# A change to a kernel

A Trainium2 kernel in raw Bass. Each change is traced through the code before it is run; then its result is given, and at the end why.

## The inputs

From the reference program:

~~~python
kernel_name = 'mk_perceiver_d1_seqx_r2_73cd9f'
~~~

The reference program's inputs, by name, type and shape:

~~~text
x: float32 [64, 32, 512]
ctx_1024: float32 [64, 257, 512]
mask_BxS2_if0: int32 [64, 257]
L0_xattn_Wk: float32 [512, 512]
L0_xattn_bk: float32 [512]
L0_xattn_Wv: float32 [512, 512]
L0_xattn_bv: float32 [512]
L0_xattn_Wq: float32 [512, 512]
L0_xattn_bq: float32 [512]
L0_xattn_Woff: float32 [80, 512]
L0_xattn_boff: float32 [80]
L0_xattn_Wo: float32 [512, 512]
L0_xattn_bo: float32 [512]
L0_attn_Wq: float32 [512, 512]
L0_attn_Wk: float32 [512, 512]
L0_attn_Wv: float32 [512, 512]
L0_attn_Wlr: float32 [512, 32]
L0_attn_Wo: float32 [512, 512]
L0_attn_conv_q: float32 [512, 4]
L0_attn_conv_k: float32 [512, 4]
L0_attn_conv_v: float32 [512, 4]
L0_attn_W_in_init: float32 [1, 4, 16, 32]
L0_attn_W_out_init: float32 [1, 4, 16, 32]
L0_ffn_gate_w: float32 [8, 512]
L0_ffn_expert_w: float32 [8, 512, 512]
~~~

## The kernel

This version passes the check below. Parts that the changes do not touch are left out, as marked.

~~~python
from contextlib import ExitStack
import numpy as np
import concourse.bass as bass
from concourse import mybir
F32 = mybir.dt.float32
I32 = mybir.dt.int32
ALU = mybir.AluOpType
ACT = mybir.ActivationFunctionType
AX = mybir.AxisListType.X
P = 128
B, L, D = 64, 32, 512
M = 257
H, HD = 16, 32
NK = 5
KC = D // P
HQ = P // HD
BG = 8
# ... lines 18 to 23 left out
TAIL, HEAD = 8, 36
W = TAIL + HEAD
PAIRS = BG // 2
# ... lines 27 to 31 left out
CREF = CMC + M
CQ = CREF + 2 * NK
# ... lines 34 to 36 left out
def shape_constants():
# ... lines 38 to 48 left out
    left = -NK // 2
    c[:, CREF:CREF + 2 * NK] = np.tile(np.arange(left, NK + left), 2)[None, :]
# ... lines 51 to 55 left out
    def __init__(self, sem, per=1):
        self.sem, self.per = sem, per
        self.base = 32 if per == 16 else per + 1
    def at(self, i, j):
        return i * self.per + j + self.base
class Round:
    def __init__(self, i, p):
        self.i, self.p, self.r = i, p, 2 * i + p
    def next(self):
        return Round(self.i + self.p, 1 - self.p)
def rounds(eng, n, emit):
    with eng.Fori(0, n // 2 - 1) as i:
        emit(Round(i, 0), False)
        emit(Round(i, 1), False)
    emit(Round(n // 2 - 1, 0), False)
    emit(Round(n // 2 - 1, 1), True)
class Chain:
    def __init__(self, eng, count, i, settle=None):
        self.eng, self.count, self.i, self.n, self.settle = eng, count, i, 0, settle
    def link(self, instruction):
        self.n += 1
        instruction.then_inc(self.count.sem, 1)
        self.eng.wait_ge(self.count.sem, self.count.at(self.i, self.n))
        if self.settle:
            self.settle(self.eng)
    def close(self):
        assert self.n == self.count.per, (self.n, self.count.per)
def bc(ap, axis, n):
    shape = list(ap.shape)
    return ap.unsqueeze(axis).broadcast_to(shape[:axis] + [n] + shape[axis:])
# ... lines 86 to 88 left out
def layer_norm(nc, m, chain, x, h, stats, mv, rstd, var, std, tiles):
    for t in range(tiles):
        chain.link(nc.vector.bn_stats(stats[:, t, :], x[:, t, :]))
    m.settle(chain.eng)
    for t in range(tiles):
        last = nc.vector.bn_aggr(mv[:, t, :], stats[:, t, :])
    last.then_inc(var.sem, 1)
    chain.eng.wait_ge(std.sem, std.at(chain.i, 1))
    chain.link(nc.vector.reciprocal(rstd[:, 0:tiles], rstd[:, 0:tiles]))
    last = None
    for t in range(tiles):
        last = nc.vector.tensor_scalar(h[:, t, :], x[:, t, :], mv[:, t, 0:1], rstd[:, t:t + 1],
                                       ALU.subtract, ALU.mult)
# ... lines 102 to 126 left out
        last = max(x for x in range(len(self.names)) if x % self.banks == n)
        sem, value = self.used(i, self.names[last])
        return sem, value - self.read[self.reader[self.names[last]]].per
class Mem:
# ... lines 131 to 133 left out
    def sb(self, name, shape, dt=F32):
        return self.ctx.enter_context(self.nc.sbuf_tensor(f"{self.tag}_{name}", shape, dt))
    def ps(self, name, shape, dt=F32):
        return self.ctx.enter_context(self.nc.psum_tensor(f"{self.tag}_psum_{name}", shape, dt))
    def count(self, name, per=1):
        self.counts.append(Count(self.ctx.enter_context(self.nc.semaphore(f"{self.tag}_sem_{name}")), per))
        return self.counts[-1]
    def start(self, eng):
        for c in self.counts:
            eng.sem_inc(c.sem, c.base)
    def settle(self, eng):
        if self.passed is None:
            self.passed = self.ctx.enter_context(self.nc.semaphore(f"{self.tag}_sem_passed"))
        eng.sem_inc(self.passed, 1)
def project_phase(nc, a, k):
    with ExitStack() as ctx:
# ... lines 150 to 154 left out
        off = m.sb("off", [P, TT, H * NK])
        stats, mv, rstd = m.sb("st", [P, TT, 6]), m.sb("mv", [P, TT, 2]), m.sb("rs", [P, TT])
        Wq, bq = m.sb("Wq", [P, KC, D]), m.sb("bq", [P, KC])
        Woff, boff = m.sb("Woff", [P, KC, H * NK]), m.sb("boff", [P, H * NK])
        mask_i, mask_f = m.sb("mi", [B, M], I32), m.sb("mf", [B, M])
        length, length_all = m.sb("len", [B, 1]), m.sb("lena", [P, 2, B])
        wide = [m.sb(f"wide{j}", [P, B // 2, KC, 2 * NK]) for j in range(4)]
        bad = m.sb("bad", [P, 1])
        ps_t, ps_q, ps_o = m.ps("t", [P, TT, D]), m.ps("q", [P, KC, GT]), m.ps("o", [P, TT, H * NK])
# ... lines 164 to 171 left out
        link, olink = m.count("link", LN_LINKS), m.count("olink")
# ... lines 173 to 177 left out
        def _(sp):
# ... lines 179 to 181 left out
            load(Round(0, 0))
# ... lines 183 to 188 left out
            rounds(sp, NG, lambda t, last: None if last else load(t.next()))
            for name, w in k["weights"].items():
                src = a[name].partition_broadcast(P) if len(a[name].shape) == 1 else a[name]
                sp.dma_start(w[:], src).then_inc(w_in.sem, 16)
            sp.wait_ge(w_in.sem, w_in.at(0, 16 * (1 + len(k["weights"]))))
# ... lines 194 to 197 left out
        def _(dve):
            def norm(t):
                chain = Chain(dve, link, t.r)
                dve.wait_ge(x_in[t.p].sem, x_in[t.p].at(t.i, 16))
                dve.wait_ge(tr_done.sem, tr_done.at(t.r, 0))
                layer_norm(nc, m, chain, xs[t.p], h, stats, mv, rstd, var, std, TT).then_inc(h_done.sem, 1)
            def offsets(t, chain):
                dve.wait_ge(o_done.sem, o_done.at(t.r, 1))
                dve.wait_ge(off_done.sem, off_done.at(t.r, 0))
                chain.link(nc.vector.tensor_tensor(off[:], ps_o[:], bc(boff[:], 1, TT), ALU.add))
                for b in range(P // L):
                    for hq in range(HQ):
                        src = off[b * L:(b + 1) * L].rearrange("p t (g h k) -> p t g h k", g=KC, h=HQ)[:, :, :, hq, :]
                        dst = k["ix"][hq * L:(hq + 1) * L, bass.ds(t.r * PAIRS, PAIRS)].rearrange(
# ... lines 212 to 214 left out
            def group(t, last):
                if not last:
                    norm(t.next())
                offsets(t, Chain(dve, olink, t.r))
            norm(Round(0, 0))
            dve.wait_ge(wq_in.sem, wq_in.at(0, 5 * 16))
            rounds(dve, NG, group)
            step = Chain(dve, plink, 0)
            step.link(nc.vector.tensor_copy(mask_f[:], mask_i[:]))
            step.link(nc.vector.tensor_scalar(mask_f[:], mask_f[:], -1.0, 1.0, ALU.mult, ALU.add))
            step.link(nc.vector.tensor_reduce(length[:], mask_f[:], AX, ALU.add))
# ... lines 226 to 230 left out
            for j, full in enumerate((n_, rn)):
                pairs = bc(length_all[:, j, :], 2, NK).rearrange("p (u v) k -> p u v k", v=2)
# ... lines 233 to 238 left out
            step.link(nc.vector.tensor_tensor(ix.rearrange("p u g v -> p (u g) v"), ix.rearrange("p u g v -> p (u g) v"),
                                              bc(k["const"][:, CREF:CREF + 2 * NK], 1, B // 2 * KC), ALU.add))
            ix, t0, t1, n_, rn = (v.rearrange(flat) for v in (ix, t0, t1, n_, rn))
            step.link(nc.vector.tensor_scalar(ix, ix, k["const"][:, CQ:CQ + 1], None, ALU.add))
            step.link(nc.vector.tensor_tensor(t0, ix, rn, ALU.mult))
            step.link(nc.vector.tensor_scalar(t0, t0, MAGIC, None, ALU.add))
            step.link(nc.vector.tensor_scalar(t0, t0, -MAGIC, None, ALU.add))
            step.link(nc.vector.tensor_tensor(t0, t0, n_, ALU.mult))
            step.link(nc.vector.tensor_tensor(ix, ix, t0, ALU.subtract))
            step.link(nc.vector.tensor_tensor(t0, ix, n_, ALU.mult))
            step.link(nc.vector.tensor_scalar(t0, t0, 0.0, None, ALU.is_lt))
            step.link(nc.vector.tensor_tensor(t0, t0, n_, ALU.mult))
            step.link(nc.vector.tensor_tensor(ix, ix, t0, ALU.add))
            step.link(nc.vector.tensor_scalar(ix, ix, 1.0 / (M - 1), 2.0, ALU.mult, ALU.mult))
            step.link(nc.vector.tensor_scalar(ix, ix, -1.0, 1.0, ALU.add, ALU.add))
            step.link(nc.vector.tensor_scalar(ix, ix, float(M), -1.0, ALU.mult, ALU.add))
            step.link(nc.vector.tensor_scalar(ix, ix, 0.5, None, ALU.mult))
            step.link(nc.vector.tensor_scalar(t0, ix, float(HEAD - 1), None, ALU.is_ge))
            step.link(nc.vector.tensor_scalar(t1, ix, float(M - TAIL), None, ALU.is_lt))
            step.link(nc.vector.tensor_tensor(t0, t0, t1, ALU.mult))
            nc.vector.tensor_reduce(bad[:, 0:1], t0, AX, ALU.max).then_inc(bad_done.sem, 1)
            dve.wait_ge(bad_ps.sem, bad_ps.at(0, 1))
            nc.vector.tensor_copy(k["flag"], ps_l[0:1, 256:257]).then_inc(flag_done.sem, 1)
        @block.tensor
        def _(pe):
            def transposes(t):
                pe.wait_ge(h_done.sem, h_done.at(t.r, 1))
                pe.wait_ge(hT_done.sem, hT_done.at(t.r, 0))
                for j in range(TT):
                    for c in range(KC):
                        last = nc.tensor.transpose(ps_t[:, j, c * P:(c + 1) * P], h[:, j, c * P:(c + 1) * P], k["ident"])
                last.then_inc(tr_done.sem, 1)
            def group(t, last):
                if not last:
                    transposes(t.next())
                pe.wait_ge(hT_done.sem, hT_done.at(t.r, TT))
                pe.wait_ge(qT_done.sem, qT_done.at(t.r, 0))
                for e in range(KC):
                    for c in range(KC):
                        mm = nc.tensor.matmul(ps_q[:, e, :], Wq[:, c, e * P:(e + 1) * P], hT[t.p][:, c, :],
                                              start=(c == 0), stop=(c == KC - 1))
                mm.then_inc(q_done.sem, 1)
                pe.wait_ge(qT_done.sem, qT_done.at(t.r, KC))
                pe.wait_ge(off_done.sem, off_done.at(t.r, 0))
                for j in range(TT):
                    for c in range(KC):
                        mm = nc.tensor.matmul(ps_o[:, j, :], QT[t.p][:, c, j * P:(j + 1) * P], Woff[:, c, :],
                                              start=(c == 0), stop=(c == KC - 1))
                mm.then_inc(o_done.sem, 1)
            pe.wait_ge(w_in.sem, w_in.at(0, 16))
            transposes(Round(0, 0))
            pe.wait_ge(wq_in.sem, wq_in.at(0, 5 * 16))
            rounds(pe, NG, group)
            pe.wait_ge(len_in.sem, len_in.at(0, 1))
            nc.tensor.matmul(ps_l[:, 0:B], length[:].broadcast_to([B, P]), k["const"][0:B, CI:CI + B],
                             start=True, stop=True).then_inc(len_ps.sem, 1)
            pe.wait_ge(bad_done.sem, bad_done.at(0, 1))
            nc.tensor.matmul(ps_l[0:1, 256:257], bad[:, 0:1], k["ones"], start=True, stop=True).then_inc(bad_ps.sem, 1)
        @block.scalar
        def _(act):
            def turned(t):
                act_deviation(nc, act, t.r, mv, rstd[:], var, std)
                act.wait_ge(tr_done.sem, tr_done.at(t.r, 1))
                act.wait_ge(q_done.sem, q_done.at(t.r - 1, 0))
                for j in range(TT):
                    nc.scalar.activation(hT[t.p][:, :, j * P:(j + 1) * P], ps_t[:, j, :].rearrange("p (c n) -> p c n", c=KC),
                                         ACT.Copy).then_inc(hT_done.sem, 1)
            def group(t, last):
                if not last:
                    turned(t.next())
                act.wait_ge(q_done.sem, q_done.at(t.r, 1))
                act.wait_ge(q_out[t.p].sem, q_out[t.p].at(t.i, 0))
                act.wait_ge(o_done.sem, o_done.at(t.r - 1, 0))
                for e in range(KC):
                    nc.scalar.activation(QT[t.p][:, e, :], ps_q[:, e, :], ACT.Identity,
                                         bias=bq[:, e:e + 1]).then_inc(qT_done.sem, 1)
                act.wait_ge(qT_done.sem, qT_done.at(t.r, KC))
                act.dma_start(a["q_scr"][bass.ds(t.r, 1)].rearrange("o p k t -> (o p) k t"), QT[t.p][:]).then_inc(q_out[t.p].sem, 16)
            act.wait_ge(wq_in.sem, wq_in.at(0, 5 * 16))
            turned(Round(0, 0))
            rounds(act, NG, group)
            for q in q_out:
                act.wait_ge(q.sem, q.at(NG // 2, 0))
class Interpolation:
    def __init__(self, m, nu, wr, ring, stride):
# ... lines 324 to 331 stand in the diff
    def act_abs(self, nc, r):
        return nc.scalar.activation(self.tent[r][:], self.tent[r][:], ACT.Abs)
    def act_tent(self, nc, r):
        return nc.scalar.activation(self.tent[r][:], self.tent[r][:], ACT.Relu, bias=1.0, scale=-1.0)
    def dve_scores(self, nc, chain, r, S):
        v = "p (u k) m -> p u k m"
        chain.link(nc.vector.tensor_tensor(self.prod[:].rearrange(v, k=NK), self.tent[r][:].rearrange(v, k=NK),
                                           bc(S, 2, NK), ALU.mult))
        chain.link(nc.vector.tensor_reduce(self.s[:].rearrange("p u k -> p (u k)"), self.prod[:], AX, ALU.add))
        chain.link(nc.vector.tensor_reduce(self.top[:], self.s[:], AX, ALU.max))
        return nc.vector.tensor_tensor(self.s[:], self.s[:], bc(self.top[:], 2, NK), ALU.subtract)
    def act_exp(self, nc):
        return nc.scalar.activation(self.e[:], self.s[:], ACT.Exp, scale=0.5 * ATT_SCALE)
    def dve_softmax(self, nc, chain):
        chain.link(nc.vector.tensor_reduce(self.tot[:], self.e[:], AX, ALU.add))
# ... lines 347 to 356 stand in the diff
        return self.dve_sum(nc)
    DVE_LINKS = 3 + 4
def attend_window_phase(nc, a, k):
    U = 2 * KC
    with ExitStack() as ctx:
        m = Mem(nc, ctx, "aw")
        two = range(2)
        craw = m.sb("craw", [P, KC, W * BG])
        cw = [m.sb(f"c{p}", [P, KC, BG, 64]) for p in two]
        Qblk = [m.sb(f"Qb{p}", [P, KC, BG, P]) for p in two]
        KT, V = [m.sb(f"K{p}", [P, KC, BG, W]) for p in two], [m.sb(f"V{p}", [P, PAIRS, D]) for p in two]
        AT, cT = m.sb("AT", [P, KC, P]), [m.sb(f"cT{p}", [P, KC, GT]) for p in two]
        Wk, Wv, bk, bv = (k["weights"][n] for n in ("xWk", "xWv", "xbk", "xbv"))
        ip = Interpolation(m, U, W, 2, 64)
        ps_kv, ps_s = m.ps("kv", [P, 2, 512]), m.ps("s", [P, 2, 512])
        ps_at, ps_av = m.ps("at", [P, KC, P]), m.ps("av", [P, 2, KC, P])
        c_in = m.count("c_in", 16)
        q_in = [m.count(f"q_in{p}", 16 * HQ) for p in two]
        c_out = [m.count(f"c_out{p}", 16) for p in two]
        zero, cw_done = m.count("zero"), m.count("cw")
        k_ps, k_cp = m.count("k_ps", KC), m.count("k_cp", KC)
        v_ps, v_cp = m.count("v_ps", PAIRS), m.count("v_cp", PAIRS)
        s_ps = m.count("s_ps", PAIRS)
        diff, ab, tent = m.count("diff", PAIRS), m.count("ab", PAIRS), m.count("tent", PAIRS)
        sc_done, ex_done = m.count("sc", PAIRS), m.count("ex", PAIRS)
        wt_done, wp_done = m.count("wt", PAIRS), m.count("wp", PAIRS)
# ... lines 383 to 389 stand in the diff
            sp.wait_ge(zero.sem, zero.at(0, 5))
            def load(t, last):
                sp.wait_ge(cw_done.sem, cw_done.at(t.r, 0))
                sp.dma_start(craw[:], a["ctx"][bass.ds(t.r, 1), :, :, 0:W * BG].rearrange("o p c w -> (o p) c w")).then_inc(c_in.sem, 16)
                sp.wait_ge(s_ps.sem, s_ps.at(t.r - 1, 0))
                for hq in range(HQ):
                    rows = slice(hq * HD, (hq + 1) * HD)
                    sp.dma_start(Qblk[t.p][rows, :, :, hq * L:(hq + 1) * L],
                                 a["q_scr"][bass.ds(t.r, 1), rows].rearrange("o p k (b q) -> (o p) k b q", q=L)
                                 ).then_inc(q_in[t.p].sem, 16)
            rounds(sp, NG, load)
        @block.gpsimd
        def _(pool):
            m.start(pool)
            for buf in (*cw, *Qblk, ip.A):
                nc.gpsimd.memset(buf[:], 0.0).then_inc(zero.sem, 1)
            pool.wait_ge(zero.sem, zero.at(0, 5))
            def reorder(t):
                pool.wait_ge(c_in.sem, c_in.at(t.r, 16))
                pool.wait_ge(v_ps.sem, v_ps.at(t.r - 1, 0))
# ... lines 410 to 431 stand in the diff
            def values(t, j):
# ... lines 433 to 457 stand in the diff
            def keys(t, e):
                pe.wait_ge(v_cp.sem, v_cp.at(t.r, 0))
                pe.wait_ge(k_cp.sem, k_cp.at(t.r, max(e - 1, 0)))
                for c in range(KC):
                    mm = nc.tensor.matmul(ps_kv[:, e % 2, 0:W * BG], Wk[:, c, e * P:(e + 1) * P], cw[t.p][:, c, :, 0:W],
                                          start=(c == 0), stop=(c == KC - 1))
                mm.then_inc(k_ps.sem, 1)
            def values(t, j):
                if j < 2:
                    pe.wait_ge(k_cp.sem, k_cp.at(t.r, KC - 1 + j))
                else:
                    pe.wait_ge(v_cp.sem, v_cp.at(t.r, j - 1))
                for c in range(KC):
                    rows = cw[t.p][:, c, 2 * j:2 * j + 2, :].rearrange("p b m -> p (b m)")
                    mm = nc.tensor.matmul(ps_kv[:, j % 2, :], rows, Wv[:, c, :], start=(c == 0), stop=(c == KC - 1))
                mm.then_inc(v_ps.sem, 1)
            def project(t):
                pe.wait_ge(cw_done.sem, cw_done.at(t.r, 1))
                for e in range(KC):
                    keys(t, e)
                for j in range(PAIRS):
                    values(t, j)
            def scores(t, j):
                if j == 0:
                    pe.wait_ge(q_in[t.p].sem, q_in[t.p].at(t.i, 16 * HQ))
                pe.wait_ge(k_cp.sem, k_cp.at(t.r, KC))
                pe.wait_ge(sc_done.sem, sc_done.at(t.r, j - 1))
                for u in range(U):
                    b, g = 2 * j + u % 2, u // 2
                    mm = nc.tensor.matmul(ps_s[:, j % 2, u * W:(u + 1) * W], Qblk[t.p][:, g, b, :], KT[t.p][:, g, b, :],
                                          start=True, stop=True)
                mm.then_inc(s_ps.sem, 1)
            def context(t, j):
                pe.wait_ge(A_done.sem, A_done.at(t.r, j + 1))
                pe.wait_ge(at_cp.sem, at_cp.at(t.r, j))
                for g in range(KC):
                    mm = nc.tensor.transpose(ps_at[:, g, :], ip.A[:, 2 * g:2 * g + 2, :].rearrange("p b m -> p (b m)"),
                                             k["ident"])
                mm.then_inc(at_ps.sem, 1)
                pe.wait_ge(at_cp.sem, at_cp.at(t.r, j + 1))
                pe.wait_ge(v_cp.sem, v_cp.at(t.r, PAIRS))
                pe.wait_ge(av_cp.sem, av_cp.at(t.r, j))
                for u in range(U):
                    b, g = u % 2, u // 2
                    rows = slice(b * 64, b * 64 + W)
                    mm = nc.tensor.matmul(ps_av[:, b, g, :], V[t.p][rows, j, g * P:(g + 1) * P], AT[rows, g, :],
                                          start=True, stop=True)
                mm.then_inc(av_ps.sem, 1)
            def group(t, last):
                n = t.next()
                for j in range(PAIRS):
                    if j + 1 < PAIRS:
                        scores(t, j + 1)
                    if not last:
                        if j == 0:
                            pe.wait_ge(cw_done.sem, cw_done.at(n.r, 1))
                            keys(n, 0)
                            keys(n, 1)
                        elif j == 1:
                            keys(n, 2)
                            keys(n, 3)
                            values(n, 0)
                        elif j == 2:
# ... lines 521 to 528 stand in the diff
            scores(Round(0, 0), 0)
            rounds(pe, NG, group)
        @block.scalar
        def _(act):
            def keys(t, e):
                act.wait_ge(k_ps.sem, k_ps.at(t.r, e + 1))
                act.wait_ge(s_ps.sem, s_ps.at(t.r - 1, 0))
                nc.scalar.activation(KT[t.p][:, e], ps_kv[:, e % 2, 0:W * BG].rearrange("p (b m) -> p b m", b=BG),
                                     ACT.Identity, bias=bk[:, e:e + 1]).then_inc(k_cp.sem, 1)
            def tents(t, j):
                act.wait_ge(diff.sem, diff.at(t.r, j + 1))
# ... lines 540 to 560 stand in the diff
                    for hq in range(HQ):
                        rows = slice(hq * HD, (hq + 1) * HD)
                        mm = nc.scalar.activation(
                            cT[t.p][rows].rearrange("p c (q b) -> p b c q", b=BG)[:, 2 * j:2 * j + 2],
                            ps_av[rows, :, :, hq * L:(hq + 1) * L], ACT.Copy)
                    mm.then_inc(av_cp.sem, 1)
                act.wait_ge(av_cp.sem, av_cp.at(t.r, PAIRS))
                act.dma_start(a["c_scr"][bass.ds(t.r, 1)].rearrange("o p k t -> (o p) k t"), cT[t.p][:]).then_inc(c_out[t.p].sem, 16)
# ... lines 569 to 574 stand in the diff
def attend_all_phase(nc, a, k):
    MT = [(0, P), (P, P), (2 * P, M - 2 * P)]
    with ExitStack() as ctx:
        m = Mem(nc, ctx, "aa")
        craw, cb = m.sb("craw", [P, KC, M * BG]), m.sb("cb", [P, KC, M])
        Q, Qblk = m.sb("Q", [P, KC, GT]), m.sb("Qb", [P, KC, P])
        KT, V = m.sb("K", [P, KC, M]), m.sb("V", [P, len(MT), D])
        AT, cT = m.sb("AT", [P, len(MT), P]), m.sb("cT", [P, KC, GT])
        Wk, Wv, bk, bv = (k["weights"][n] for n in ("xWk", "xWv", "xbk", "xbv"))
        ip = Interpolation(m, 1, M, 1, M)
        ps, ps_at, ps_av = m.ps("big", [P, KC, 512]), m.ps("at", [P, len(MT), P]), m.ps("av", [P, 512])
        c_in, q_in, c_out = m.count("c_in", 16), m.count("q_in", 16), m.count("c_out", 16)
        zero, cb_done, qb_done = m.count("zero"), m.count("cb"), m.count("qb")
        k_ps, k_cp, v_ps, v_cp, s_ps = m.count("kp"), m.count("kc"), m.count("vp"), m.count("vc"), m.count("sp")
        diff, ab, tent = m.count("diff", KC), m.count("ab", KC), m.count("tent", KC)
        sc_done, ex_done, A_done = m.count("sc", KC), m.count("ex", KC), m.count("A", KC)
        at_ps, at_cp, av_ps, av_cp = m.count("atp", KC), m.count("atc", KC), m.count("avp", KC), m.count("avc", KC)
        link, plink = m.count("link", KC * ip.DVE_LINKS), m.count("plink", HQ)
        block = ctx.enter_context(nc.Block())
        @block.sync
        def _(sp):
            with sp.Fori(0, NG) as i:
                sp.wait_ge(av_cp.sem, av_cp.at(i * BG, 0))
                sp.dma_start(craw[:], a["ctx"][bass.ds(i, 1)].rearrange("o p c w -> (o p) c w")).then_inc(c_in.sem, 16)
                sp.dma_start(Q[:], a["q_scr"][bass.ds(i, 1)].rearrange("o p k t -> (o p) k t")).then_inc(q_in.sem, 16)
                sp.wait_ge(av_cp.sem, av_cp.at(i * BG + BG, 0))
                sp.dma_start(a["c_scr"][bass.ds(i, 1)].rearrange("o p k t -> (o p) k t"), cT[:]).then_inc(c_out.sem, 16)
            sp.wait_ge(c_out.sem, c_out.at(NG, 0))
        @block.gpsimd
        def _(pool):
            m.start(pool)
            nc.gpsimd.memset(Qblk[:], 0.0).then_inc(zero.sem, 1)
            pool.wait_ge(zero.sem, zero.at(0, 1))
            with pool.Fori(0, NG) as i:
                pool.wait_ge(q_in.sem, q_in.at(i, 16))
                m.settle(pool)
                with pool.Fori(0, PAIRS) as u:
                    for v in range(2):
                        r = i * BG + u * 2 + v
                        pool.wait_ge(s_ps.sem, s_ps.at(r, 0))
                        m.settle(pool)
                        steps = Chain(pool, plink, r, m.settle)
                        for hq in range(HQ):
                            rows = slice(hq * HD, hq * HD + HD)
                            steps.link(nc.gpsimd.tensor_copy(Qblk[rows, :, hq * L:(hq + 1) * L],
                                                             Q[rows, :, bass.ds(u * 2 * L + v * L, L)]))
                        pool.sem_inc(qb_done.sem, 1)
                        for g in range(KC):
                            pool.wait_ge(A_done.sem, A_done.at(r, g))
                            ix = k["ix"][:, bass.ds(i * PAIRS + u, 1), g, v, :].rearrange("p b k -> p (b k)")
                            ip.pool_difference(nc, 0, k["const"][:, CMC:CMC + M], ix).then_inc(diff.sem, 1)
                            pool.wait_ge(diff.sem, diff.at(r, g + 1))
        @block.vector
        def _(dve):
            with dve.Fori(0, B) as r:
                chain = Chain(dve, link, r)
                dve.wait_ge(v_ps.sem, v_ps.at(r, 1))
                for t, (_, n) in enumerate(MT):
                    last = nc.vector.tensor_tensor(V[0:n, t, :], ps[0:n, t, :], bv[0:n, :], ALU.add)
                last.then_inc(v_cp.sem, 1)
                for g in range(KC):
                    dve.wait_ge(s_ps.sem, s_ps.at(r, 1))
                    dve.wait_ge(tent.sem, tent.at(r, g + 1))
                    dve.wait_ge(A_done.sem, A_done.at(r, g))
                    ip.dve_scores(nc, chain, 0, ps[:, g:g + 1, 0:M]).then_inc(sc_done.sem, 1)
                    dve.wait_ge(ex_done.sem, ex_done.at(r, g + 1))
                    dve.wait_ge(at_ps.sem, at_ps.at(r, g))
                    ip.dve_weights(nc, chain, 0).then_inc(A_done.sem, 1)
                chain.close()
        @block.tensor
        def _(pe):
            with pe.Fori(0, B) as r:
                pe.wait_ge(cb_done.sem, cb_done.at(r, 1))
                pe.wait_ge(sc_done.sem, sc_done.at(r, 0))
                for e in range(KC):
                    for c in range(KC):
                        last = nc.tensor.matmul(ps[:, e, 0:M], Wk[:, c, e * P:(e + 1) * P], cb[:, c, :],
                                                start=(c == 0), stop=(c == KC - 1))
                last.then_inc(k_ps.sem, 1)
                pe.wait_ge(k_cp.sem, k_cp.at(r, 1))
# ... lines 655 to 663 left out
                last.then_inc(s_ps.sem, 1)
                for g in range(KC):
                    pe.wait_ge(A_done.sem, A_done.at(r, g + 1))
                    pe.wait_ge(at_cp.sem, at_cp.at(r, g))
                    for t, (at, n) in enumerate(MT):
                        last = nc.tensor.transpose(ps_at[0:n, t, :], ip.A[:, 0, at:at + n], k["ident"])
# ... lines 670 to 677 left out
        def _(act):
            with act.Fori(0, NG) as i:
                act.wait_ge(c_in.sem, c_in.at(i, 16))
                act.wait_ge(c_out.sem, c_out.at(i, 0))
                with act.Fori(0, BG) as b:
# ... lines 683 to 687 left out
                    act.wait_ge(s_ps.sem, s_ps.at(r, 0))
# ... lines 689 to 691 left out
                    for g in range(KC):
                        act.wait_ge(diff.sem, diff.at(r, g + 1))
                        ip.act_abs(nc, 0).then_inc(ab.sem, 1)
                        act.wait_ge(ab.sem, ab.at(r, g + 1))
                        ip.act_tent(nc, 0).then_inc(tent.sem, 1)
                        act.wait_ge(sc_done.sem, sc_done.at(r, g + 1))
                        ip.act_exp(nc).then_inc(ex_done.sem, 1)
# ... lines 699 to 720 left out
def fast_phase(nc, a, k):
    S2 = 2 * KC
    with ExitStack() as ctx:
# ... lines 724 to 740 left out
        at, atT = m.sb("at", [P, 2, KC, P]), m.sb("atT", [P, 2, KC, P])
        atop, asum = m.sb("atop", [P, S2]), m.sb("asum", [P, S2])
        w = k["weights"]
        Wo, Wp, Wo2, Wlr = w["xWo"], {n: w[f"aW{n}"] for n in "qkv"}, w["aWo"], w["aWlr"]
        bo, conv, wi, wt, wr = w["xbo"], w["conv"], w["aWin"], w["aWout"], w["aWout_rows"]
# ... lines 746 to 759 left out
        link, slink = m.count("link", LINKS), m.count("slink", 3)
# ... lines 761 to 771 left out
        def _(pool):
            m.start(pool)
            with pool.Fori(0, NG) as i:
                pool.wait_ge(hT_done.sem, hT_done.at(i, 1))
                pool.wait_ge(*front.full(i, "y0"))
                m.settle(pool)
                for c in range(KC):
                    src = bc(bc(hT[:, c, 0:BG], 1, HQ), 3, DI)
# ... lines 780 to 782 left out
        def _(dve):
            st = Chain(dve, slink, 0)
# ... lines 785 to 787 left out
            for hq in range(HQ):
                rows, cols = slice(hq * HD, (hq + 1) * HD), slice(hq * HD, (hq + 1) * HD)
                for dst, src in ((win0, wi), (wout0, wt)):
                    nc.vector.tensor_copy(dst[rows, :, cols].rearrange("p g (b d) -> p g b d", b=BG), bc(src[rows], 2, BG))
                last = nc.vector.tensor_copy(wrow0[rows, :, cols], wr[rows])
# ... lines 793 to 795 left out
            def enter(i, ch):
                dve.wait_ge(x_in.sem, x_in.at(i, 16))
                for t in range(TT):
                    dve.wait_ge(*front.full(i, f"y{t}"))
                    last = nc.vector.tensor_tensor(x1[:, t, :], front.bank(f"y{t}"), xs[:, t, :], ALU.add)
                    last.then_inc(front.read["dve"].sem, 1)
                dve.wait_ge(*front.used(i, "y1"))
                ch.link(nc.vector.tensor_tensor(x1[:], x1[:], bc(bo[:], 1, TT), ALU.add))
                dve.sem_inc(x1_done.sem, 1)
                layer_norm(nc, m, ch, x1, h, stats, mv, rstd, var, std, TT).then_inc(h_done.sem, 1)
            def convolve(i, ch):
                for n, name in enumerate("qkv"):
                    for b in range(KC):
                        fill, y = f"{name}{b}", f[name][:, b, :]
                        dve.wait_ge(base_done.sem, base_done.at(i, n * KC + b + 1))
                        for s_ in (1, 2, 3):
                            last = nc.vector.scalar_tensor_tensor(
                                y[:, s_ * BG:], front.bank(fill)[:, 0:GT - s_ * BG], conv[:, n, b, 3 - s_:4 - s_],
                                y[:, s_ * BG:], ALU.mult, ALU.add)
# ... lines 815 to 819 left out
            def rates(i, ch):
                dve.wait_ge(*front.full(i, "lr"))
                nc.vector.tensor_scalar(lr[:], front.bank("lr")[:, 0:6 * H].rearrange("p (c n) -> p c n", c=3), 0.001, None,
                                        ALU.add).then_inc(z_done.sem, 1)
# ... lines 824 to 826 left out
                ch.link(nc.vector.scalar_tensor_tensor(lrs[:], lr[:], 0.0, lrs[:], ALU.max, ALU.add))
# ... lines 828 to 834 left out
            def chunk(i, ch, c):
                for j, n in enumerate((f"sk{c}", f"sq{c}")):
                    dve.wait_ge(*back.full(i, n))
                    s = back.bank(n).rearrange("p (n d) -> p n d", d=DI)
                    ch.link(nc.vector.tensor_reduce(top[:, j, :], s, AX, ALU.max))
                    nc.vector.tensor_tensor(e[:, j, :].rearrange("p (n d) -> p n d", d=DI), s, bc(top[:, j, :], 2, DI),
# ... lines 841 to 846 left out
                ch.link(nc.vector.tensor_reduce(flat, rows, AX, ALU.add))
                ch.link(nc.vector.reciprocal(flat, flat))
                by = tot[:].rearrange("p j (h b) -> p (j h) b", b=BG)
                ch.link(nc.vector.tensor_tensor(by, by, bc(own, 1, 2 * H), ALU.mult))
                rate = lrs[:, c, :].rearrange("p (h j) -> p h j", j=2)[:, :, 1]
                k_by = tot[:, 0, :].rearrange("p (h b) -> p h b", b=BG)
                ch.link(nc.vector.tensor_tensor(k_by, k_by, bc(rate, 2, BG), ALU.mult))
                nc.vector.tensor_tensor(rows, rows, bc(flat, 2, DI), ALU.mult).then_inc(p_done.sem, 1)
            def causal_products(i, c):
                for h_ in range(HQ):
                    n = f"qk{c}{h_}"
                    dve.wait_ge(*back.full(i, n))
                    nc.vector.tensor_tensor(qk[:, h_], back.bank(n, KC), bc(causal, 1, KC),
# ... lines 860 to 862 left out
            def add_own_heads(i, ch, fill, j, old, new):
                dve.wait_ge(*back.full(i, fill))
                g4 = grad[:, j, :].rearrange("p (g n) -> p g n", g=KC)
                nc.vector.tensor_tensor(g4, back.bank(fill, KC), bc(head, 1, KC), ALU.mult).then_inc(back.read["dve"].sem, 1)
                dve.wait_ge(*back.used(i, fill))
                return nc.vector.tensor_tensor(new[:], old[:], g4, ALU.add)
            def attention(i, ch, it):
                for j, n in enumerate((f"si{it}", f"so{it}")):
                    dve.wait_ge(*back.full(i, n))
                    nc.vector.tensor_tensor(at[:, j], back.bank(n, KC), bc(neg, 1, KC), ALU.add).then_inc(back.read["dve"].sem, 1)
                dve.wait_ge(*back.used(i, f"so{it}"))
                ch.link(nc.vector.tensor_reduce(atop[:], at[:].rearrange("p j g n -> p (j g) n"), AX, ALU.max))
# ... lines 875 to 882 left out
                nc.vector.tensor_tensor(by, by, bc(asum[:], 2, P), ALU.mult).then_inc(n_done.sem, 1)
# ... lines 884 to 887 left out
            def leave(i):
                dve.wait_ge(x_out.sem, x_out.at(i, 0))
                for t in range(TT):
                    dve.wait_ge(*back.full(i, f"z{t}"))
                    nc.vector.tensor_tensor(x2[:, t, :], back.bank(f"z{t}"), x1[:, t, :], ALU.add).then_inc(back.read["dve"].sem, 1)
                dve.wait_ge(*back.used(i, "z1"))
                dve.sem_inc(x2_done.sem, 1)
            with dve.Fori(0, NG) as i:
                ch = Chain(dve, link, i)
# ... lines 897 to 907 left out
                ch.close()
# ... lines 909 to 1047 left out
def experts_phase(nc, a, k):
    with ExitStack() as ctx:
# ... lines 1050 to 1062 left out
        link = m.count("link", LN_LINKS + TT * 4 + 1)
# ... lines 1064 to 1078 left out
        def _(dve):
            with dve.Fori(0, NG) as i:
                ch = Chain(dve, link, i)
# ... lines 1082 to 1085 left out
                ch.link(nc.vector.tensor_tensor(acc[:], x2[:], h[:], ALU.add))
                dve.sem_inc(x_done.sem, 1)
                for t in range(TT):
                    dve.wait_ge(*ring.full(i, f"g{t}"))
                    s = ring.bank(f"g{t}")[:, 0:E]
                    ch.link(nc.vector.tensor_reduce(best[:, 0:1], s, AX, ALU.max))
# ... lines 1092 to 1094 left out
                    ch.link(nc.vector.tensor_reduce(best[:, 1:2], sc[:], AX, ALU.max))
                    ch.link(nc.vector.tensor_scalar(pick[:, t, :], sc[:], best[:, 1:2], None, ALU.is_equal))
                    for e in range(E):
                        dve.wait_ge(*ring.full(i, f"y{e}_{t}"))
                        nc.vector.scalar_tensor_tensor(acc[:, t, :], ring.bank(f"y{e}_{t}"), pick[:, t, e:e + 1], acc[:, t, :],
                                                       ALU.mult, ALU.add).then_inc(ring.read["dve"].sem, 1)
                        dve.wait_ge(*ring.used(i, f"y{e}_{t}"))
                dve.sem_inc(o_done.sem, 1)
                ch.close()
# ... lines 1104 to 1130 left out
def layer(nc, a, upto=9, force_all=False):
    with ExitStack() as ctx:
        m = Mem(nc, ctx, "all")
        k = {"const": m.sb("const", [P, CN]), "ix": m.sb("ix", [P, B // 2, KC, 2, NK])[:]}
        k["flag"] = m.sb("flag", [1, 1], I32)[:]
        k["weights"] = {n: m.sb(n, [P, *a[n].shape[len(a[n].shape) > 1:]]) for n in WEIGHTS}
# ... lines 1137 to 1188 left out
~~~

## The check

Each version is built for the chip and then run in the instruction-level simulator with its race detector on. The run must end, and the outputs must be finite and agree with the reference within bounds. A version can fail by a data race, a semaphore race, a deadlock, NaN or inf, wrong values, a read of memory that it has not written, or a refusal by the build. The simulator fills memory that was never written with NaN and refuses most reads of bytes that still belong to an earlier tile.

## Change 1, to the kernel above

~~~diff
--- before.py
+++ after.py
@@ -324,8 +324,10 @@
         self.nu, self.wr = nu, wr
         self.tent = [m.sb(f"tent{r}", [P, nu * NK, wr]) for r in range(ring)]
         self.prod = m.sb("prod", [P, nu * NK, wr])
+        self.wtent = m.sb("wtent", [P, nu * NK, wr])
         self.A = m.sb("A", [P, nu, stride])
-        self.s, self.e = m.sb("s", [P, nu, NK]), m.sb("e", [P, nu, NK])
+        self.s = m.sb("s", [P, nu, NK])
+        self.e = m.sb("e", [P, nu, NK])
         self.top, self.tot = m.sb("top", [P, nu]), m.sb("tot", [P, nu])
     def pool_difference(self, nc, r, rows, ix):
         return nc.gpsimd.tensor_tensor(self.tent[r][:], bc(rows, 1, self.nu * NK), bc(ix, 2, self.wr), ALU.subtract)
@@ -347,10 +349,10 @@
         chain.link(nc.vector.reciprocal(self.tot[:], self.tot[:]))
         return nc.vector.scalar_tensor_tensor(self.e[:], self.e[:], 0.5, bc(self.tot[:], 2, NK), ALU.mult, ALU.mult)
     def weigh(self, eng, r):
-        return eng.tensor_tensor(self.prod[:], self.tent[r][:], bc(self.e[:].rearrange("p u k -> p (u k)"), 2, self.wr),
+        return eng.tensor_tensor(self.wtent[:], self.tent[r][:], bc(self.e[:].rearrange("p u k -> p (u k)"), 2, self.wr),
                                  ALU.mult)
     def dve_sum(self, nc):
-        return nc.vector.tensor_reduce(self.A[:, :, 0:self.wr], self.prod[:].rearrange("p (u k) m -> p u m k", k=NK), AX, ALU.add)
+        return nc.vector.tensor_reduce(self.A[:, :, 0:self.wr], self.wtent[:].rearrange("p (u k) m -> p u m k", k=NK), AX, ALU.add)
     def dve_weights(self, nc, chain, r):
         chain.link(self.dve_softmax(nc, chain))
         chain.link(self.weigh(nc.vector, r))
@@ -383,7 +385,7 @@
         A_done, at_ps, at_cp = m.count("A", PAIRS), m.count("at_ps", PAIRS), m.count("at_cp", PAIRS)
         av_ps, av_cp = m.count("av_ps", PAIRS), m.count("av_cp", PAIRS)
         av_ps.base = 2 * PAIRS + 1
-        link = m.count("link", PAIRS * 5)
+        link, xlink = m.count("link", 3), m.count("xlink", 2)
         block = ctx.enter_context(nc.Block())
         @block.sync
         def _(sp):
@@ -410,22 +412,24 @@
                 m.settle(pool)
                 nc.gpsimd.tensor_copy(cw[t.p][:, :, :, 0:W], craw[:].rearrange("p c (m b) -> p c b m", b=BG)).then_inc(cw_done.sem, 1)
             def difference(t, j):
-                pool.wait_ge(A_done.sem, A_done.at(t.r, j - 1))
+                pool.wait_ge(wp_done.sem, wp_done.at(t.r, j - 1))
                 ix = k["ix"][:, bass.ds(t.r * PAIRS + j, 1)].rearrange("p u g v k -> p (u g v k)")
                 ip.pool_difference(nc, j % 2, k["const"][:, CMC:CMC + W], ix).then_inc(diff.sem, 1)
             def group(t, last):
                 for j in range(PAIRS):
-                    if j + 1 < PAIRS:
-                        difference(t, j + 1)
+                    pool.wait_ge(wt_done.sem, wt_done.at(t.r, j + 1))
+                    pool.wait_ge(A_done.sem, A_done.at(t.r, j))
+                    m.settle(pool)
+                    ip.weigh(nc.gpsimd, j % 2).then_inc(wp_done.sem, 1)
+                    if j + 2 < PAIRS:
+                        difference(t, j + 2)
                     elif not last:
-                        difference(t.next(), 0)
+                        difference(t.next(), j + 2 - PAIRS)
                     if j == 0 and not last:
                         reorder(t.next())
-                    pool.wait_ge(wt_done.sem, wt_done.at(t.r, j + 1))
-                    m.settle(pool)
-                    ip.weigh(nc.gpsimd, j % 2).then_inc(wp_done.sem, 1)
             reorder(Round(0, 0))
             difference(Round(0, 0), 0)
+            difference(Round(0, 0), 1)
             rounds(pool, NG, group)
         @block.vector
         def _(dve):
@@ -433,25 +437,28 @@
                 dve.wait_ge(v_ps.sem, v_ps.at(t.r, j + 1))
                 dve.wait_ge(av_ps.sem, av_ps.at(t.r - 1, j + 1 - PAIRS))
                 nc.vector.tensor_tensor(V[t.p][:, j, :], ps_kv[:, j % 2, :], bv[:], ALU.add).then_inc(v_cp.sem, 1)
+            def scores(t, j):
+                dve.wait_ge(s_ps.sem, s_ps.at(t.r, j + 1))
+                dve.wait_ge(tent.sem, tent.at(t.r, j + 1))
+                S = ps_s[:, j % 2, 0:U * W].rearrange("p (u m) -> p u m", m=W)
+                ip.dve_scores(nc, Chain(dve, link, t.r * PAIRS + j), j % 2, S).then_inc(sc_done.sem, 1)
             def group(t, last):
-                chain = Chain(dve, link, t.r)
                 for j in range(PAIRS):
-                    dve.wait_ge(s_ps.sem, s_ps.at(t.r, j + 1))
-                    dve.wait_ge(tent.sem, tent.at(t.r, j + 1))
-                    dve.wait_ge(A_done.sem, A_done.at(t.r, j))
-                    S = ps_s[:, j % 2, 0:U * W].rearrange("p (u m) -> p u m", m=W)
-                    ip.dve_scores(nc, chain, j % 2, S).then_inc(sc_done.sem, 1)
+                    dve.wait_ge(ex_done.sem, ex_done.at(t.r, j + 1))
+                    ip.dve_softmax(nc, Chain(dve, xlink, t.r * PAIRS + j)).then_inc(wt_done.sem, 1)
+                    if j + 1 < PAIRS:
+                        scores(t, j + 1)
+                    elif not last:
+                        scores(t.next(), 0)
                     if not last:
                         for v in ((), (0,), (1, 2), (3,))[j]:
                             values(t.next(), v)
-                    dve.wait_ge(ex_done.sem, ex_done.at(t.r, j + 1))
-                    ip.dve_softmax(nc, chain).then_inc(wt_done.sem, 1)
                     dve.wait_ge(wp_done.sem, wp_done.at(t.r, j + 1))
                     dve.wait_ge(at_ps.sem, at_ps.at(t.r, j))
                     ip.dve_sum(nc).then_inc(A_done.sem, 1)
-                chain.close()
             for j in range(PAIRS):
                 values(Round(0, 0), j)
+            scores(Round(0, 0), 0)
             rounds(dve, NG, group)
         @block.tensor
         def _(pe):
@@ -521,8 +528,8 @@
                             values(n, 1)
                             values(n, 2)
                         else:
+                            scores(n, 0)
                             values(n, 3)
-                            scores(n, 0)
                     context(t, j)
             pe.wait_ge(zero.sem, zero.at(0, 5))
             project(Round(0, 0))
@@ -540,21 +547,27 @@
                 ip.act_abs(nc, j % 2).then_inc(ab.sem, 1)
                 act.wait_ge(ab.sem, ab.at(t.r, j + 1))
                 ip.act_tent(nc, j % 2).then_inc(tent.sem, 1)
+            def weights(t, j):
+                act.wait_ge(sc_done.sem, sc_done.at(t.r, j + 1))
+                act.wait_ge(wp_done.sem, wp_done.at(t.r, j))
+                ip.act_exp(nc).then_inc(ex_done.sem, 1)
             def group(t, last):
                 n = t.next()
                 for j in range(PAIRS):
                     if j + 1 < PAIRS:
-                        tents(t, j + 1)
+                        weights(t, j + 1)
                     elif not last:
-                        tents(n, 0)
-                    act.wait_ge(sc_done.sem, sc_done.at(t.r, j + 1))
-                    ip.act_exp(nc).then_inc(ex_done.sem, 1)
+                        weights(n, 0)
                     if not last and j < 2:
                         keys(n, 2 * j)
                         keys(n, 2 * j + 1)
                     act.wait_ge(at_ps.sem, at_ps.at(t.r, j + 1))
                     act.wait_ge(av_ps.sem, av_ps.at(t.r, j))
                     nc.scalar.activation(AT[:], ps_at[:], ACT.Copy).then_inc(at_cp.sem, 1)
+                    if j + 2 < PAIRS:
+                        tents(t, j + 2)
+                    elif not last:
+                        tents(n, j + 2 - PAIRS)
                     act.wait_ge(av_ps.sem, av_ps.at(t.r, j + 1))
                     if j == 0:
                         act.wait_ge(c_out[t.p].sem, c_out[t.p].at(t.i, 0))
@@ -569,6 +582,8 @@
             for e in range(KC):
                 keys(Round(0, 0), e)
             tents(Round(0, 0), 0)
+            tents(Round(0, 0), 1)
+            weights(Round(0, 0), 0)
             rounds(act, NG, group)
             for c in c_out:
                 act.wait_ge(c.sem, c.at(NG // 2, 0))
~~~

### Trace

1. The hunks in order.
 - Interpolation: new SBUF buffer `wtent`; `s` and `e` are only written on two lines; `weigh` and `dve_sum` move from `prod` to `wtent` (window and all phases).
 - Window counters: `link` goes from per 20 to per 3, and `xlink` (per 2) is new.
 - GpSimd: `difference` waits on `wp_done` instead of `A_done`. `weigh` moves first in the trip and gains an `A_done` wait. Differences run two pairs ahead, `reorder` comes after, and there is an extra prologue difference.
 - VectorE: `scores` runs one pair ahead, after the softmax, and its `A_done` wait is gone.
 - TensorE: `scores(n, 0)` goes before `values(n, 3)`.
 - ScalarE: new `weights` one pair ahead with a `wp_done` wait; `tents` two ahead, after the AT copy; the prologue gains two calls.

2. Space. `wtent` in the window phase is 8*5*44*4 = 7040 bytes. The phase's other buffers: craw 5632, cw 16384, Qblk 32768, KT 11264, V 16384, AT 2048, cT 8192, two tents 14080, prod 7040, A 2048, small ones 384. With `wtent` that is 123264. `ix` adds 5120. The constants and the `WEIGHTS` list are left out. Seven 512x512 weights, as the printed names suggest, would be 57344 plus a few KiB. That gives roughly 195 KB against about 212 KB usable, so no overflow can be shown. In the all-windows phase the buffer is 5*257*4 = 5140 bytes beside much smaller tensors.

3. Chain counts. `dve_scores` links three times (product, reduce, max), and `link` has per 3, base 4. For pair 0 of round 0 the waits are 5, 6, 7; for pair 1 they are 8, 9, 10. `dve_softmax` links twice; `xlink` base 3 gives waits 4, 5, then 6, 7. The index `t.r * PAIRS + j` runs without a gap, and `scores(t.next(), 0)` uses index 4(r+1). The last scored pair is pair 3 of the last round, since the `elif not last` arm is skipped. `m.start` gives both bases, and no first wait can be met without it. `attend_all` still needs 3 + 4 links: its softmax gives 3 with the outer link and `weigh` gives 1. The counts agree.

4. `e` has one copy. Can exp of pair j+1 overwrite weights that GpSimd still reads? `weights(t, j)` has `act.wait_ge(wp_done.sem, wp_done.at(t.r, j))`: for j=1 in round 0 that is 6, base 5 plus weigh 0. For `weights(n, 0)` it is all four weighs of round r. Weigh j itself waits for `wt_done.at(t.r, j + 1)`, the softmax's final write. The buffer is guarded in both directions.

5. `s` and `top` also have one copy. VectorE writes `s` for pair j+1 only after `ex_done.at(t.r, j + 1)`, when exp j has read it. Exp j had waited for `sc_done`, so the subtract that reads `top` is finished too. `tot`: the last softmax instruction reads it, and the next softmax comes after `wp_done.at(t.r, j + 1)`, whose weigh waited for that very instruction.

6. The removed `A_done` wait on VectorE protected `prod` between the sum and the next scores. `prod` is now written and read only in `dve_scores`, where the reduce that reads it is linked. `wtent` is written by weigh j after `A_done.at(t.r, j)`, so sum j-1 has read it; sum j waits for `wp_done`. For j=0 of round r+1 the wait covers sum 3 of round r. `A` itself is rewritten after `at_ps.at(t.r, j)`, once the earlier transposes are complete.

7. `tent` ring of two. `difference(t, j)` rewrites tent[j%2], last used by pair j-2, and waits `wp_done.at(t.r, j - 1)`, meaning weighs through j-2. Numbers: pair 2 waits 6 (weigh 0); pair 0 of round 1 waits 8 (weighs 0 to 2); pair 1 waits 9 (weigh 3). Weigh j-2 comes after the softmax, hence after the scores read and the ScalarE passes. Prologue values are 4 and 5, already met by the base. Do back-to-back prologue differences confuse `diff`? The old order also issued differences 0 and 1 in succession, its second wait being met by the base, with the same increments from the same engine. The slots they write are distinct. ScalarE waits `diff.at(t.r, j + 1)` per pair, and `tents` 0 and 1 stood in succession before as well.

8. PSUM. `scores(t, j)` on TensorE waits `sc_done.at(t.r, j - 1)`, so bank j%2 has been read. For `scores(n, 0)` this means pairs 0 to 2 of r; pair 2 used bank 0, while VectorE may read bank 1. `values(n, 3)` waits `v_cp.at(n.r, 2)`, so bank 1 of `ps_kv` is free after values 1. Keys for n are all copied before `scores(n, 0)` through `k_cp.at(n.r, KC)`. `ps_at` and `ps_av` keep their `at_cp` and `av_cp` guards. The Trainium skill's PSUM page calls for guarding by bank and quadrant, and each of these guards covers a whole bank.

9. Does the new lookahead deadlock?
 - Prologue: differences 0 and 1, tents 0 and 1, scores 0, exp 0.
 - Trip 0: softmax 0, then scores 1 (tent 1 ready, TensorE has issued scores 1), weigh 0, sum 0. ScalarE takes exp 1 once scores 1 and weigh 0 are done. GpSimd does difference 2, then `reorder(n)`, which needs only the load and old values. TensorE then does keys 0 and 1, copied by ScalarE after exp 1, then context 0. ScalarE copies AT, then tents 2.
 - Trip 1: scores 2 on VectorE needs tent 2 and TensorE's scores 2, both behind context 0, which does not need trip 1. Exp 2 needs scores 2 and weigh 1; weigh 1 needs sum 0. Keys 2 and 3 follow exp 2, then `values(n, 0)`, VectorE's copy, sum 1, context 1.

10. Trip 2: scores 3 needs tent 3, made after AT copy 1. Values 1 and 2 need `v_cp` from values 0, and that copy preceded sum 1. Trip 3: `scores(n, 0)` needs tent (n,0), made in ScalarE trip 2 from GpSimd's trip 2 difference. TensorE issues scores before values 3, matching VectorE's order. Exp (n,0) needs weigh 3, which needs sum 2. Tents (n,1) follow difference (n,1) in trip 3. The last round skips every next-round item on all engines alike. No cycle appears.

11. Semaphore order. Each changed counter has one producer after start. Weigh 3 in the last round, with no difference between, still waits sum 2, which waited weigh 2. The `wt`, `sc` and `ex` increments are separated by dependent waits.

12. `V[n.p]` and `Qblk` reuse: `av_ps.at(t.r - 1, j + 1 - PAIRS)` and `s_ps.at(t.r - 1, 0)` stand unchanged, and of these two moving `scores(n, 0)` earlier affects only `Qblk[n.p]`, guarded by `q_in`. Operand kinds are unchanged: GpSimd touches only SBUF, and VectorE scores have one PSUM input.

13. Weighing. The riskiest access is exp j+1 over the single `e`, closed by `act.wait_ge(wp_done.sem, wp_done.at(t.r, j))`. Next is `wtent`, closed by the new `A_done` wait on GpSimd. The remaining doubt is the unseen constants for space. The forecast is that the version should pass.

Verdict before the run: it passes the check (chance of passing: 88 in 100).

### Result

The version passed the check.

## Why change 1 passed

A near version deadlocked:

~~~text
DeadlockException: Deadlock detected!
simulate(): machine quiescent with 21 timeline(s) still parked — deadlock:
  Core 0: PE waits for ACT, ACT waits for DVE, DVE waits for PE.
  The program has branches, so an instruction said to be still to come may never run.
  Core 0: PE is stuck at I-1967 (Matmult, kernel.py:479): aw_sem_k_cp (Sem132) is 11 and must be >= 12. ACT I-2553 (Activation, kernel.py:543) adds 1 on each pass of its loop, and ACT is stuck in that loop at I-2583; 11 more instructions would add to it.
[cut]
~~~

From that version to this one:

~~~diff
--- before.py
+++ after.py
@@ -447,11 +447,11 @@
                     dve.wait_ge(ex_done.sem, ex_done.at(t.r, j + 1))
                     ip.dve_softmax(nc, Chain(dve, xlink, t.r * PAIRS + j)).then_inc(wt_done.sem, 1)
-                    if not last:
-                        for v in ((), (0,), (1, 2), (3,))[j]:
-                            values(t.next(), v)
                     if j + 1 < PAIRS:
                         scores(t, j + 1)
                     elif not last:
                         scores(t.next(), 0)
+                    if not last:
+                        for v in ((), (0,), (1, 2), (3,))[j]:
+                            values(t.next(), v)
                     dve.wait_ge(wp_done.sem, wp_done.at(t.r, j + 1))
                     dve.wait_ge(at_ps.sem, at_ps.at(t.r, j))
@@ -529,6 +529,6 @@
                             values(n, 2)
                         else:
+                            scores(n, 0)
                             values(n, 3)
-                            scores(n, 0)
                     context(t, j)
             pe.wait_ge(zero.sem, zero.at(0, 5))
~~~

The easiest place to break was VectorE's order inside a trip. Exp for pair j+1 now stands on ScalarE before `keys(n, 2 * j)`. So VectorE must reach `scores(t, j + 1)` before it waits for the next round's values, and the block `if j + 1 < PAIRS: scores(t, j + 1)` ahead of the `values(t.next(), v)` loop ensures this.

The near version had these two the other way round. Its message fits round 0, trip 1. `values(n, 0)` on TensorE waits `k_cp.at(1, 3)` = 4 + 3 + 5 = 12. The count is 11: base 5, four copies for round 0, and keys 0 and 1 of round 1. Key copy 2 is behind `weights(t, 2)` on ScalarE, which is likely where it is stuck, waiting on `sc_done`. VectorE owed `scores(t, 2)` but was likely parked in `values(t.next(), 0)` on `v_ps`, which only the parked TensorE matmul can raise.

The rule comes from the code and the message: blocking waits in in-order streams must not close a cycle. With scores first, exp 2, key copies 2 and 3, and the values follow.

The TensorE swap looks unneeded for this: `values(n, 3)` there waits only for `v_cp.at(n.r, 2)`, met in trip 2 (not run separately).

On a chip. No chip run of this version is shown, and a pass in the simulator leaves that open.

The trace in hindsight. The forecast was right. Step 9 decided it: in trip 1 it takes VectorE's scores 2, exp 2, then "Keys 2 and 3 follow exp 2, then `values(n, 0)`", the very chain that the near version closed into a cycle. Step 10 carries it through trips 2 and 3. The final weighing ranks the single `e` and `wtent` as riskiest and does not single out this order.

Two details are false, and neither changes the forecast. Step 10 says that values 1 and 2 need `v_cp` from values 0. Only `values(n, 2)` does; `values(n, 1)` waits for `k_cp.at(n.r, KC)`, the four key copies. Step 2 says that the all-windows phase has much smaller tensors, but its `craw` alone is 4*257*8*4 = 32896 bytes. That phase's total, about 75 KB with `wtent`, is smaller. Recounting gives 5, 6, 7 and 8, 9, 10 for `link`, 4, 5 and 6, 7 for `xlink`, 6, 8 and 9 for the difference waits, and 123264 bytes.

Step 2 rested on left-out constants and guessed weights; the pass settles the space doubt. It also settles, for the simulator, the doubts over `e`, `wtent` and the tent ring.

To carry over. When a software pipeline is moved one stage ahead on several in-order engines, compare each engine's order of old-round and next-round work: any item that another engine needs before it can feed this one must stand before the wait for that feed.
